# A change to a kernel

A Trainium2 kernel in raw Bass. Each change is traced through the code before it is run; then its result is given, and at the end why.

## The inputs

From the reference program:

~~~python
kernel_name = 'mk_pixart_resid_d2_seqx_r4_0a0f34'
~~~

The reference program's inputs, by name, type and shape:

~~~text
x: float32 [8, 256, 256]
ctx_1024: float32 [8, 120, 256]
condB_tau: float32 [8]
fside_BxS2_0: float32 [8, 120]
L0_xcond_Wq: float32 [256, 256]
L0_xcond_bq: float32 [256]
L0_xcond_Wk: float32 [256, 256]
L0_xcond_bk: float32 [256]
L0_xcond_Wv: float32 [256, 256]
L0_xcond_bv: float32 [256]
L0_xcond_Wo: float32 [256, 256]
L0_xcond_bo: float32 [256]
L0_ffn_ln1_g: float32 [256]
L0_ffn_ln1_b: float32 [256]
L0_ffn_ln2_g: float32 [256]
L0_ffn_ln2_b: float32 [256]
L0_ffn_wq: float32 [256, 256]
L0_ffn_bq: float32 [256]
L0_ffn_wk: float32 [256, 256]
L0_ffn_bk: float32 [256]
L0_ffn_wv: float32 [256, 256]
L0_ffn_bv: float32 [256]
L0_ffn_wo: float32 [256, 256]
L0_ffn_bo: float32 [256]
L0_ffn_gate_w: float32 [256, 8]
L0_ffn_gate_b: float32 [8]
L0_ffn_w1: float32 [8, 256, 1024]
L0_ffn_b1: float32 [8, 1024]
L0_ffn_w2: float32 [8, 1024, 256]
L0_ffn_b2: float32 [8, 256]
L1_xcond_Wq: float32 [256, 256]
L1_xcond_bq: float32 [256]
L1_xcond_Wk: float32 [256, 256]
L1_xcond_bk: float32 [256]
L1_xcond_Wv: float32 [256, 256]
L1_xcond_bv: float32 [256]
L1_xcond_Wo: float32 [256, 256]
L1_xcond_bo: float32 [256]
L1_ffn_Wc: float32 [256, 32, 4]
L1_ffn_bc: float32 [32, 4]
L1_ffn_W1: float32 [32, 4, 256, 32]
L1_ffn_b1: float32 [32, 4, 32]
L1_ffn_W2: float32 [32, 4, 256, 32]
L1_ffn_b2: float32 [32, 4, 256]
~~~

## The kernel

This version passes the check below. Parts that the changes do not touch are left out, as marked.

~~~python
from contextlib import ExitStack
import concourse.bass as bass
from concourse import mybir
from concourse.alu_op_type import AluOpType as ALU
F32 = mybir.dt.float32
BF = mybir.dt.bfloat16
I32 = mybir.dt.int32
U32 = mybir.dt.uint32
ACT = mybir.ActivationFunctionType
AX = mybir.AxisListType
NT = 16
NB = 8
CK = 120
CAP = 2048
NTILE = 23
EPS = 1e-5
QP = (0, 0, 0, 1, 1, 2)
KP = (0, 1, 2, 0, 1, 0)
T_KEYS = ((-3.01, -2.92, -2.8), (), (-3.03, -2.92, -2.8))
T_CROSS = (-3.7, -3.4, -2.95, -2.75, -2.5, -2.25)
# ... lines 21 to 27 stand in the diff
T_BEFORE = (-4.8, -3.95)
T_LOADS = (-3.2, -1.5, -0.5, 0.5, 1.0, 1.6)
T_WEIGHTS = (13.3, 13.6, 13.9, 14.2, 14.4, 14.6, 14.8, 15.1, 15.4)
V_BQ, V_BK = (0, 4, 8), (2, 6, 10)
V_G1, V_B1, V_G2, V_B2 = 12, 14, 16, 18
V_TAU, V_BC, V_BM1, V_BF1, V_GB = 20, 28, 29, 61, 125
C_DESC, C_K128, C_J, C_TIE, C_TRI, C_BASE, C_E, C_P, C_TOK = 0, 8, 24, 47, 79, 143, 151, 159, 160
def layer(n):
    return n // NB
def cross(n):
    return layer(n) != 1
def units(n):
# ... lines 40 to 44 left out
def pipeline(first, count, others):
# ... lines 46 to 48 left out
    def task(times, *segments):
        tasks.append([times, list(segments), 0])
    for n in range(first, first + count):
        m, L = n - first, layer(n)
        e = EARLY[m] if m < 3 else m
        def at(times):
            return [(e if times[0] < -2 else m) + t for t in times]
        if cross(n):
            task(at(T_KEYS[L]), [("kp", n)], [("ks", n), ("vp", n)], [("kr", n), ("kd", n)])
            task(at(T_CROSS), [("na", n, 0)], [("nb", n, 0)], [("zt", n)], [("qp", n)], [("qs", n)], [("qd", n), ("of", n)])
        else:
            task(at(T_SELF), [("na", n, 0)], [("nb", n, 0), ("na", n, 1)], [("nb", n, 1)], [("zt", n)], [("qp", n)],
                 [("qs", n), ("kp", n)], [("qd", n), ("ks", n)], [("kr", n), ("kd", n), ("vp", n), ("of", n)])
        per = 4 if cross(n) else 8
        segments = []
        for qt in range(2):
            for u in range(per):
# ... lines 66 to 72 stand in the diff
        if L == 2:
            task(at(T_FRONT), [("na", n, 3)], [("nb", n, 3)], [("ft", n)], [("fw", n)], [("fm", n)], [("fp", n)])
    for times, segments in others:
        task(times, *segments)
    tasks.sort(key=lambda t: t[0][0])
    out = []
# ... lines 79 to 87 left out
    for n in range(first, first + count):
        m, U = n - first, units(n)
        for h in range(2 * U):
            if h % 2 == 0:
                out.append(("sc", n, h // 2))
            elif h > 1:
                out.append(("pv", n, h // 2 - 1))
            sides(m + (h + 1) / (2 * U))
        out.append(("pv", n, U - 1))
    for k in range(48):
        sides(count + k / 8)
# ... lines 99 to 102 left out
def order():
    out = [("in", 0), ("a0",), ("tb", 0)]
    out += pipeline(0, 16, [
        (T_LOADS, [[("ld", i)] for i in range(6)]),
        ((NB + 2.5,), [[("w3",)]]),
        (T_WEIGHTS, [[("ew", k)] for k in range(9)])])
# ... lines 109 to 119 left out
    for b in range(NB):
        t = max(NB + T_GATHER[0] + T_GATHER[1] * b, b + T_FRONT[-1] + 0.1)
        others.append(([t, t + T_GATHER[1] / 2], [[("gp", b, 0), ("gc", b, 0, 0), ("gc", b, 0, 1)],
                                                  [("gp", b, 1), ("gc", b, 1, 0), ("gc", b, 1, 1)]]))
    out += pipeline(16, 8, others)
    out += [("ex",), ("e1", 0)]
    for b in range(4):
        if b + 1 < 4:
            out.append(("e1", b + 1))
        out += [("e2", b, q) for q in range(8)]
# ... lines 130 to 143 left out
def count(what, *key):
    return NO[what][key]
class Ring:
    def __init__(self, size, users):
        self.of, self.free = {}, {}
        users = list(users)
        for k, (step, left) in enumerate(users):
            self.of[step] = k % size
            self.free[step] = users[k - size][1] if k >= size else None
# ... lines 153 to 160 stand in the diff
        elif what == "gl":
            yield s, ("gate", 7 * (key[0] - 8) + 1)
        elif what == "gr":
            yield s, ("rank", 5 * (key[0] - 8) + 2)
        elif what == "ft":
            yield s, ("f_turned", 2 * (key[0] - 16) + 1)
        elif what == "fw":
            yield s, ("perm0", key[0] - 15)
        elif what == "fp":
            yield s, ("perm_turned", key[0] - 15)
        elif what == "cnt":
            yield s, ("rows_of", 1)
        elif what == "ro":
            yield s, ("zt_done", NO["ro"][tuple(key)])
        elif what == "be":
            yield (*s, 0), ("mid_a", key[0] + 1)
            yield (*s, 1), ("mid_b", key[0] + 1)
        elif what == "e1":
            yield s, ("up", key[0] + 1)
        elif what == "e2":
            yield s, ("down", 8 * key[0] + key[1] + 1)
        elif what == "tu":
            yield s, ("turned_b" if key[0] % 2 else "turned_a", key[0] // 2 + 1)
SPLIT = {s: k for k, s in enumerate(s for s in STEPS if s[0] in ("qp", "kp"))}
UNIT = {s[1:]: k for k, s in enumerate(s for s in STEPS if s[0] == "sc")}
BANKS = Ring(3, bank_users())
def score_users():
    for what, *key in STEPS:
        s = (what, *key)
        if what == "sc":
            yield s, (("exp", UNIT[tuple(key)] + 1),)
        elif what == "fi":
            yield s, (("up_a", key[0] + 1), ("up_b", key[0] + 1))
        elif what == "gp":
            yield s, (("sorted_a" if key[1] == 0 else "sorted_b", 2 * key[0] + 2),)
        elif what == "cm" and key[0] % 2 == 0:
            yield s, (("added", key[0] // 2 + 1),)
PAIRS = Ring(2, score_users())
NORM = {s[1:]: k for k, s in enumerate(s for s in STEPS if s[0] == "na")}
HT = Ring(2, [(s, ("logits", s[1] - 7) if s[0] == "gt" else ("choice", s[1] - 15)) for s in STEPS if s[0] in ("gt", "ft")])
class Gate:
    def __init__(self, engine, sems):
        self.engine, self.sems, self.passed = engine, sems, {}
    def wait_ge(self, name, value):
        if self.passed.get(name, 0) < value:
            self.engine.wait_ge(self.sems[name], value)
            self.passed[name] = value
    def free(self, signal):
        if signal is not None:
            self.wait_ge(*signal)
SPLITS = list(SPLIT)
LOW = {(s[0][0] + "p", s[1]): k for k, s in enumerate(s for s in STEPS if s[0] in ("qs", "ks"))}
NB_AT = {s[1:]: k + 1 for k, s in enumerate(s for s in STEPS if s[0] == "nb")}
Z_STEPS = [s[1] for s in STEPS if s[0] == "zt"]
def build(nc, D, out, stack):
# ... lines 216 to 221 stand in the diff
    ov = out.rearrange("(t p) d -> p t d", p=128)
    ibv = ib.rearrange("(a b) o -> a (b o)", b=128)
    base = nc.sbuf_base + (-nc.sbuf_base) % 64
    def at(name, shape, dt, off):
        return nc.alloc_sbuf_tensor_at(name, shape, dt, offset=off)
    def size(shape, dt):
# ... lines 228 to 231 left out
    class Area:
        def __init__(self, start, end=nc.sbuf_usable_end):
            self.p, self.end = start, end
        def new(self, name, shape, dt=F32):
            t = at(name, shape, dt, self.p)
            self.p += size(shape, dt)
            assert self.p <= self.end, (name, self.p, self.end)
            return t
        def ring(self, name, count, shape, dt=F32):
            return [self.new(f"{name}{i}", shape, dt) for i in range(count)]
    def over(ap, n, d):
        return ap.unsqueeze(d).broadcast_to([*ap.shape[:d], n, *ap.shape[d:]])
# ... lines 244 to 253 left out
    st = g0.ring("st", 3, [128, 2, 6])
    mvs = g0.ring("mv", 3, [128, 8])
# ... lines 256 to 259 left out
    hT = g0.ring("ghT", 2, [128, 2, 256])
    pos = g0.new("pos", [128, NT], I32)
    posf = g0.new("posf", [128, NT])
    ohb = g0.ring("ohb", 2, [128, 3, 8], BF)
    mx = g0.new("mx", [128, 2])
    rk = g0.new("rk", [128, 2, 8])
    carry = g0.ring("carry", 2, [128, 8])
    Wb = g0.ring("W_", 2, [128, 2560])
# ... lines 268 to 271 left out
    U = nc.alloc_psum_tensor("U", [128, 512], F32)
    MB = [nc.alloc_psum_tensor(f"MB{i}", [128, 512], F32) for i in range(3)]
    class Attention:
        def __init__(self, tag, ksw):
            s, m = Area(s_at, r_at), Area(r_at, r_end)
            self.ctx = Area(r_end - 8192, r_end).new(f"ctx{tag}", [128, 2, NB * CK])
# ... lines 278 to 289 stand in the diff
            self.rq = m.ring(f"rq{tag}_", 2, [128, 2, 256])
            self.sp3 = m.ring(f"sp{tag}_", 4, [128, 3, 2, 256], BF)
            self.stacks = m.new(f"QK{tag}", [128, 4, 4096 + 16 * ksw], BF)
            self.Qs = [self.stacks[:, i, 0:4096].rearrange("p (h n) -> p h n", h=16) for i in range(4)]
            self.Ks = [self.stacks[:, i, 4096:].rearrange("p (h n) -> p h n", h=16) for i in range(4)]
            self.ksw = ksw
            self.Va = m.ring(f"Va{tag}_", 4, [128, 1 if ksw == CK else 2, 16, 32])
            self.P = m.ring(f"P{tag}_", 3, [128, 1024])
# ... lines 298 to 301 left out
    def att(n):
        return AA if n < 16 else AB
# ... lines 304 to 331 left out
    zt = ma.ring("zt", 3, [128, 256])
    mzT = ma.ring("mzT", 2, [128, 2, 128])
    mid = ma.new("mid", [128, 1024])
    mdT = ma.new("mdT", [128, 8, 128])
    yt = ma.ring("yt", 3, [128, 256])
# ... lines 337 to 346 left out
    Yz = fz.ring("Yz", 2, [128, 2, 256])
    z01 = at("z01", [128, NT, 2, 256], BF, y_at)
    BD = [at(f"BD{i}", [128, 8, 4, 64], F32, y_at + 8192 * i) for i in range(2)]
    c2 = ta.new("c2", [128, 2, 128])
    Tmp = ta.ring("etmp", 2, [128, 8, 64])
    Yn = ta.ring("Yn", 2, [128, 2, 256])
    names = ("idb va delta tb na nb split_m v_done max_done mh recip o_scaled resid gate rank cnt rows_of own up_b mid_b "
# ... lines 354 to 364 stand in the diff
    def bank(*step):
        return MB[BANKS.of[step]]
    def pair(*step):
        return PS[PAIRS.of[step]]
    def tag(n):
        return "a" if n < 16 else "b"
# ... lines 371 to 374 left out
    def z_of(n):
        return count("zt", n) - 1
    def landed(what, n):
        per = {"q": 96, "k": 96, "m": 16, "r": 16}[what]
        uses = n // 4 + 1
        if what == "r":
            uses = len([s for s in STEPS if s[0] == "kr" and s[1] <= n and s[1] % 4 == n % 4 and s[1] not in range(12, 16)])
        return f"d_{what}{n % 4}", per * uses
    def ended(n):
        return "pv", UNIT[n, units(n) - 1] + 1
    def split_landed(k):
        what, n = SPLITS[k]
        return landed(what[0], n)
    def norm_io(n, i):
# ... lines 389 to 391 left out
        if i == 0:
            ready = ((f"d_x{b}", 16), ("resid", NO["p2"].get((n - 8,), 0)), ("back", b + 1))[layer(n)]
        else:
            ready = (None, ("nb", NORM[n, 0] + 1), ("resid", NO["p2"].get((n,), 0)), ("resid", NO["p2"].get((n,), 0)))[i]
        if (i == 0 and cross(n)) or i == 1:
            z = att(n).z[z_of(n) % 2]
# ... lines 398 to 405 left out
    def tensor(e):
        g = Gate(e, sems)
        def z_turn(n):
            z, b = att(n).z[z_of(n) % 2], bank("zt", n)
# ... lines 410 to 415 left out
            i.then_inc(sems["z_t"], 1)
        def project_in(what, n):
# ... lines 418 to 422 left out
            else:
                rhs, cols = A.zT[z_of(n) % 2], 256
                g.wait_ge("z_turned", z_of(n) + 1)
# ... lines 426 to 431 left out
            i.then_inc(sems["proj"], 1)
        def values_in(n):
# ... lines 434 to 445 left out
            i.then_inc(sems["v_t"], 1)
        def maxima(n, u):
            A, b = att(n), bank("mx", n, u)
# ... lines 449 to 455 left out
            g.free(BANKS.free["mx", n, u])
# ... lines 457 to 459 left out
            i.then_inc(sems["mx"], 1)
        def max_turn(n):
            A, b = att(n), bank("mt", n)
            g.wait_ge("idb", 1)
            g.wait_ge("mh", 4 * (n + 1))
            g.free(BANKS.free["mt", n])
            for qt in range(2):
                i = e.matmul(b[0:32, 128 * qt:128 * qt + 128], A.Mh[(2 * n + qt) % 4][:, :], idb[:, :], start=True, stop=True)
            i.then_inc(sems["mt"], 1)
        def scores(n, u):
            A, ps = att(n), pair("sc", n, u)
# ... lines 471 to 473 left out
            for signal in PAIRS.free["sc", n, u] or ():
                g.free(signal)
            for m, (half, gg, j) in enumerate(place(n, u)):
                for kt in range(tiles):
                    c, h = 256 * (tiles * m + kt), 2 * (4 * gg + j) + half
                    i = e.matmul(ps[0:keys, c:c + 256], K[0:101, h, keys * kt:keys * kt + keys], Q[0:101, h, :],
                                 start=True, stop=True)
            i.then_inc(sems["sc"], 1)
        def values(n, u):
            A, unit = att(n), UNIT[n, u]
            V, p = A.Va[n % 4], A.P[unit % 3]
            keys, tiles = (CK, 1) if cross(n) else (128, 2)
            g.wait_ge("v_done", count("vp", n))
            g.wait_ge("exp", unit + 1)
            g.wait_ge("u_copied", 2 * n + place(n, u)[0][0])
            for m, (half, gg, j) in enumerate(place(n, u)):
                for kt in range(tiles):
                    c = 256 * (tiles * m + kt)
# ... lines 492 to 507 stand in the diff
            g.free(BANKS.free["p2", n])
            for tt in range(2):
                for half in range(2):
                    i = e.matmul(b[:, 256 * tt:256 * tt + 256], o[:, half, 128 * tt:128 * tt + 128], W.o[:, half, :],
                                 start=half == 0, stop=half == 1)
            i.then_inc(sems["p2"], 1)
        def gate_turn(n):
            b = bank("gt", n)
            g.wait_ge("nb", NB_AT[n, 2])
            g.free(BANKS.free["gt", n])
# ... lines 518 to 521 left out
            i.then_inc(sems["gt"], 1)
        def gate_logits(n):
            b, h = bank("gl", n), hT[HT.of["gt", n]]
            g.wait_ge("d_gw", 16)
            g.wait_ge("g_turned", n - 7)
            g.free(BANKS.free["gl", n])
# ... lines 528 to 530 left out
            i.then_inc(sems["logits"], 1)
        def gate_rank(n):
            b, o = bank("gr", n), ohb[n % 2]
# ... lines 534 to 536 left out
            g.free(BANKS.free["gr", n])
            e.matmul(b[:, 0:24], lo[:, 0, :], o[:, :, :], start=True, stop=False)
            for tt in range(2):
                i = e.matmul(b[:, 8 * tt + 8:24], lo[:, 1, :], over(o[:, tt, :], 2 - tt, 1), start=False, stop=tt == 1)
            i.then_inc(sems["gr"], 1)
        def table():
            b = bank("cnt")
            g.wait_ge("d_i", 16)
            g.free(BANKS.free["cnt",])
            e.transpose(b[:, 0:128], ids[:, :], idf[:, :]).then_inc(sems["table"], 1)
        def tile_in(j):
            b = bank("ro", j)
            g.wait_ge(f"d_z{j % 3}", 16 * (j // 3 + 1))
            g.free(BANKS.free["ro", j])
            for k in range(2):
                i = e.transpose(b[:, 128 * k:128 * k + 128], zt[j % 3][:, 128 * k:128 * k + 128], idf[:, :])
            i.then_inc(sems["ztr"], 1)
        expert = {}
        def tile_up(j):
# ... lines 556 to 566 left out
            i.then_inc(sems["up_mm"], 1)
        def tile_turn(j):
            for h in range(2):
# ... lines 570 to 574 left out
                i.then_inc(sems["mid_t"], 1)
        def tile_down(j):
# ... lines 577 to 583 left out
            i.then_inc(sems["down_mm"], 1)
        def front_turn(n):
# ... lines 586 to 591 left out
            i.then_inc(sems["ft"], 1)
        def front_choice(n):
# ... lines 594 to 599 left out
            i.then_inc(sems["choice"], 1)
        def perm_turn(n):
# ... lines 602 to 606 left out
            i.then_inc(sems["pt"], 1)
        def sort(b, k):
# ... lines 609 to 615 left out
            for r in range(4):
                if r >= 2:
                    g.wait_ge("gp", done + r - 1)
# ... lines 619 to 625 left out
                i.then_inc(sems["gp"], 1)
        def sets_up(b):
            m = bank("e1", b)
# ... lines 629 to 631 left out
            g.free(BANKS.free["e1", b])
# ... lines 633 to 638 left out
            i.then_inc(sems["e1"], 1)
        def sets_down(b, q):
            m, bd = bank("e2", b, q), BD[b % 2]
            g.wait_ge(f"d_v2{(0, 1, 2, 0)[b]}", 32 if b in (0, 3) else 16)
            g.wait_ge("relu", b + 1)
            g.free(BANKS.free["e2", b, q])
# ... lines 645 to 647 left out
            i.then_inc(sems["e2"], 1)
        def turn(m):
            b = bank("tu", m)
            g.wait_ge("down", 32)
            g.free(BANKS.free["tu", m])
# ... lines 653 to 655 left out
            i.then_inc(sems["turn"], 1)
        def combine(m):
            half, ps = m % 2, pair("cm", m - m % 2)
            g.wait_ge("turned_b" if m % 2 else "turned_a", m // 2 + 1)
            if half == 0:
                for signal in PAIRS.free["cm", m] or ():
                    g.free(signal)
            for n in range(2):
                j = 2 * half + n
# ... lines 665 to 671 stand in the diff
        for what, *key in STEPS:
            if what in does:
                does[what](*key)
    def scalar(e):
        g = Gate(e, sems)
        def turned(b, dst, step, scale=None, bias=None):
# ... lines 678 to 684 left out
        def z_turn(n):
            k = z_of(n)
            g.wait_ge("z_t", k + 1)
            if k >= 2:
                before = Z_STEPS[k - 2]
                if cross(before):
                    g.wait_ge("proj", SPLIT["qp", before] + 1)
                else:
                    g.wait_ge("v_t", count("vp", before))
            norm = (V_G1, V_B1) if layer(n) == 1 else ()
            turned(bank("zt", n), att(n).zT[k % 2], n, *norm).then_inc(sems["z_turned"], 1)
        def project_in(what, n):
            A, b, k, L = att(n), bank(what, n), SPLIT[what, n], layer(n)
            cols = CK if what == "kp" and cross(n) else 256
            hi, f32 = A.sp3[k % 4][:, 0, :, 0:cols], A.tq[k % 2][:, :, 0:cols]
            if what == "qp" and cross(n):
                g.wait_ge("tb", 2 if L == 0 else 4)
# ... lines 702 to 706 left out
            g.wait_ge("proj", k + 1)
            for dst in (hi, f32):
                if dst is f32:
                    g.wait_ge("split_r", k - 1)
                    g.wait_ge("delta", 4 if n < 16 else 8)
                for half in range(2):
                    src = b[:, 256 * half:256 * half + cols]
                    if what == "qp" and cross(n):
                        i = e.activation(dst[:, half, :], src, ACT.Identity, bias=A.tb[:, half, n % NB:n % NB + 1],
                                         scale=vcol(V_TAU + n % NB))
                    else:
                        i = e.activation(dst[:, half, :], src, ACT.Identity,
                                         bias=vcol((V_BQ if what == "qp" else V_BK)[L] + half))
            i.then_inc(sems["split_f"], 1)
        def max_turn(n):
            g.wait_ge("mt", n + 1)
            if n >= 2:
                g.wait_ge(*landed("m", n - 2))
            e.activation(att(n).mT[n % 2][:, :], bank("mt", n)[0:32, 0:256], ACT.Identity).then_inc(sems["max_turned"], 1)
        def scores(n, u):
            unit = UNIT[n, u]
            keys, p, ps = CK if cross(n) else 128, att(n).P[unit % 3], pair("sc", n, u)
            g.wait_ge("sc", unit + 1)
            g.wait_ge("pv", unit - 2)
            e.activation(p[0:keys, :], ps[0:keys, :], ACT.Exp, scale=0.25).then_inc(sems["exp"], 1)
        def values(n, u):
            half, gg, j = place(n, u)[-1]
# ... lines 734 to 740 stand in the diff
            g.wait_ge("gt", n - 7)
            g.free(HT.free["gt", n])
            turned(bank("gt", n), hT[HT.of["gt", n]], n, V_G2, V_B2).then_inc(sems["g_turned"], 1)
        def tile_in(j):
            b = bank("ro", j)
            g.wait_ge("ztr", j + 1)
            g.wait_ge("up_mm", j - 1)
# ... lines 748 to 751 left out
        def tile_up(j):
            g.wait_ge("mid_t", 2 * j)
            g.wait_ge("up_mm", j + 1)
            e.activation(mid[:, 0:512], pair("fi", j)[:, 0:512], ACT.Identity).then_inc(sems["up_a"], 1)
        def tile_turn(j):
            g.wait_ge("cnt", 10)
            v = e.value_load(te[0:1, j:j + 1], min_val=0, max_val=7)
            g.wait_ge("down_mm", j)
            g.wait_ge("mid_t", 2 * j + 1)
# ... lines 761 to 764 left out
        def front_turn(n):
            b = n - 16
            g.wait_ge("ft", b + 1)
            g.free(HT.free["ft", n])
            turned(bank("ft", n), hT[HT.of["ft", n]], n).then_inc(sems["f_turned"], 1)
            e.activation(z01[:, two(b), 0, :], Yz[n % 2][:, :, :], ACT.Identity).then_inc(sems["f_turned"], 1)
        def front_choice(n):
            b = n - 16
            g.wait_ge("choice", b + 1)
            e.activation(perm[:, 8 * b:8 * b + 8, :], bank("fw", n)[:, 0:256].rearrange("p (n t) -> p n t", t=32),
                         ACT.Identity, bias=vcol(V_BC)).then_inc(sems["perm0"], 1)
        def perm_turn(n):
            g.wait_ge("pt", n - 15)
            e.activation(pT[:, two(n - 16), :], bank("fp", n)[:, 0:256].rearrange("p (t s) -> p t s", t=2),
                         ACT.Identity).then_inc(sems["perm_turned"], 1)
        def sort(b, k, c):
            if k == 0:
                g.wait_ge("gp", 4 * count("gp", b, k))
                g.wait_ge("pv", len(UNIT))
                dst = G[:, k, :, 8 * b:8 * b + 8].rearrange("p s (t a c) -> p c a t s", a=2, c=2)
                src = pair("gp", b, k)[:, :].rearrange("p (c a t s) -> p c a t s", c=2, a=2, t=2)
                e.activation(dst[:, c], src[:, c], ACT.Identity).then_inc(sems["sorted_a"], 1)
        def sets_up(b):
            g.wait_ge("bd0", 2)
            g.wait_ge("e2", 8 * (b - 1))
# ... lines 790 to 793 left out
        def turn(m):
            if m % 2 == 0:
                g.wait_ge("comb", m - 1)
                g.wait_ge("turn", m + 1)
# ... lines 798 to 800 left out
                "sc": scores, "pv": values, "gt": gate_turn, "ro": tile_in, "fi": tile_up, "be": tile_turn,
# ... lines 802 to 805 left out
    def vector(e):
# ... lines 807 to 810 left out
        def ones_and_delta(A, t):
# ... lines 812 to 815 left out
            e.tensor_copy(A.dsp[:, 0, :], A.dr).then_inc(sems["delta"], 1)
            g.wait_ge("delta", k + 1)
            e.tensor_tensor(A.dr1, A.dr, A.dsp[:, 0, :], ALU.subtract).then_inc(sems["delta"], 1)
            g.wait_ge("delta", k + 2)
            e.tensor_copy(A.dsp[:, 1, :], A.dr1).then_inc(sems["delta"], 1)
            g.wait_ge("delta", k + 3)
            e.tensor_tensor(A.dsp[:, 2, :], A.dr1, A.dsp[:, 1, :], ALU.subtract).then_inc(sems["delta"], 1)
        def second_attention():
            g.wait_ge("down_mm", NTILE)
            ones_and_delta(AB, "b")
        def query_bias(L):
            g.wait_ge("d_vec", 16)
            for half in range(2):
                e.tensor_scalar(att(8 * L).tb[:, half, :], vec[:, V_TAU:V_TAU + 8], vcol(V_BQ[L] + half), None,
                                ALU.mult).then_inc(sems["tb"], 1)
        def norm_stats(n, i):
            k = NORM[n, i]
            r = k % 3
            src, _, ready = norm_io(n, i)
            g.wait_ge(*ready)
            g.wait_ge("nb", k - 2)
            for t in range(2):
                e.bn_stats(st[r][:, t, :], src[t]).then_inc(sems["na"], 1)
# ... lines 839 to 843 left out
        def norm_apply(n, i):
            k = NORM[n, i]
            r = k % 3
            src, dst, _ = norm_io(n, i)
            if (i == 0 and cross(n)) or i == 1:
                g.wait_ge("z_t", z_of(n) - 1)
# ... lines 850 to 856 left out
            for t in range(2):
                o = e.tensor_scalar(dst[t], src[t], mv[r][:, t, 0:1], rs[r][:, t:t + 1], ALU.subtract, ALU.mult)
            o.then_inc(sems["nb"], 1)
        def split_mid(what, n):
            A, k = att(n), SPLIT[what, n]
# ... lines 862 to 864 left out
        def values_in(n):
            A, W, b = att(n), LW[layer(n)], bank("vp", n)
# ... lines 867 to 870 left out
            g.wait_ge("v_t", count("vp", n))
# ... lines 872 to 876 left out
        def maxima(n, u):
            A, b = att(n), bank("mx", n, u)
            heads, keys = (4, CK) if cross(n) else (2, 256)
            qt, h0 = u // (16 // heads), u % (16 // heads) * heads
            g.wait_ge("mx", count("mx", n, u))
            if h0 == 0:
                g.wait_ge("mh", 2 * (2 * n + qt - 1))
            e.tensor_reduce(A.nm[qt][:, h0:h0 + heads], b[:, 0:heads * keys].rearrange("p (h s) -> p h s", h=heads),
                            AX.X, ALU.max, negate=True).then_inc(sems["max_done"], 1)
        def max_split(n, qt):
            A, k = att(n), 2 * n + qt
            mh, nm = A.Mh[k % 4], A.nm[qt]
            heads = 4 if cross(n) else 2
            g.wait_ge("max_done", count("mx", n, (qt + 1) * (16 // heads) - 1))
            g.wait_ge("mt", n - 1)
            e.tensor_copy(mh[:, 0:16], nm[:, :]).then_inc(sems["mh"], 1)
            g.wait_ge("mh", 2 * k + 1)
# ... lines 894 to 906 stand in the diff
            g.wait_ge("p2", count("p2", n))
            e.tensor_tensor(res, res, bank("p2", n)[:, :].rearrange("p (t d) -> p t d", t=2),
                            ALU.add).then_inc(sems["resid"], 1)
        def gate_logits(n):
            b, lg, k = n - 8, oh[:, two(n - 8), :], 7 * (n - 8)
            g.wait_ge("d_vec", 16)
            g.wait_ge("d_cst", 16)
            g.wait_ge("logits", b + 1)
            e.tensor_tensor(lg, bank("gl", n)[:, 0:16].rearrange("p (t e) -> p t e", e=8),
                            over(vec[:, V_GB:V_GB + 8], 2, 1), ALU.add).then_inc(sems["gate"], 1)
            g.wait_ge("gate", k + 1)
            e.tensor_reduce(mx[:, :], lg, AX.X, ALU.max).then_inc(sems["gate"], 1)
            g.wait_ge("gate", k + 2)
            e.tensor_tensor(lg, lg, over(mx[:, :], 8, 2), ALU.is_equal).then_inc(sems["gate"], 1)
            g.wait_ge("gate", k + 3)
            e.tensor_tensor(lg, lg, over(cst[:, C_DESC:C_DESC + 8], 2, 1), ALU.mult).then_inc(sems["gate"], 1)
            g.wait_ge("gate", k + 4)
            e.tensor_reduce(mx[:, :], lg, AX.X, ALU.max).then_inc(sems["gate"], 1)
            g.wait_ge("gate", k + 5)
            e.tensor_tensor(lg, lg, over(mx[:, :], 8, 2), ALU.is_equal).then_inc(sems["gate"], 1)
            g.wait_ge("gate", k + 6)
            g.wait_ge("ohb0", 2)
            g.wait_ge("gr", b - 1)
            e.tensor_copy(ohb[b % 2][:, 0:2, :], lg).then_inc(sems["gate"], 1)
        def gate_rank(n):
            b, lg, k = n - 8, oh[:, two(n - 8), :], 5 * (n - 8)
            old = carry[(b - 1) % 2][:, :] if b else cst[:, C_BASE:C_BASE + 8]
            m = bank("gr", n)
            g.wait_ge("gr", b + 1)
            g.wait_ge("rank", k)
            e.tensor_tensor(rk[:, :, :], m[:, 0:16].rearrange("p (t e) -> p t e", e=8), over(old, 2, 1),
# ... lines 938 to 940 left out
            e.tensor_tensor(rk[:, :, :], rk[:, :, :], lg, ALU.mult).then_inc(sems["rank"], 1)
# ... lines 942 to 945 left out
        def table():
            p = cst[:, C_P:C_P + 1]
            g.wait_ge("p2", 16)
# ... lines 949 to 957 left out
            e.tensor_tensor(tri[:, :, :], over(nt[:, :], 8, 1), cst[:, C_TRI:C_TRI + 64].rearrange("p (a b) -> p a b", a=8),
                            ALU.mult).then_inc(sems["cnt"], 1)
# ... lines 960 to 979 left out
            e.tensor_tensor(ep[:, :], ep[:, :], bex[:, :], ALU.mult).then_inc(sems["cnt"], 1)
            g.wait_ge("cnt", 15)
            e.tensor_reduce(col[:, 1:2], ep[:, :], AX.X, ALU.add).then_inc(sems["cnt"], 1)
            e.tensor_scalar(col[:, 2:3], col[:, 0:1], CAP / 128, p, ALU.mult, ALU.add).then_inc(sems["cnt"], 1)
# ... lines 984 to 989 left out
            g.wait_ge("table", 1)
            e.tensor_copy(rows_of[:, :], bank("cnt")[:, 0:NTILE]).then_inc(sems["rows_of"], 1)
        def own_rows():
            e.tensor_scalar(offs[:, :], bex[:, :], 128.0, None, ALU.mult).then_inc(sems["own"], 1)
# ... lines 994 to 996 left out
            e.tensor_tensor(rka[:, :, :], oh[:, :, :], over(offs[:, :], NT, 1), ALU.mult).then_inc(sems["own"], 1)
# ... lines 998 to 1004 left out
        def tile_up(j):
            g.wait_ge("mid_t", 2 * j)
            g.wait_ge("up_mm", j + 1)
            e.tensor_copy(mid[:, 512:1024], pair("fi", j)[:, 512:1024]).then_inc(sems["up_b"], 1)
        expert = {}
        def tile_turn(j):
            g.wait_ge("cnt", 10)
            expert[j] = e.value_load(te[0:1, j:j + 1], min_val=0, max_val=7)
            g.wait_ge("down_mm", j)
            g.wait_ge("mid_t", 2 * j + 2)
# ... lines 1015 to 1018 left out
        def tile_down(j):
            g.wait_ge("d_b2", 16)
            g.wait_ge(f"d_y{j % 3}", 16 * (j // 3))
            g.wait_ge("down_mm", j + 1)
# ... lines 1023 to 1032 left out
        def front_max(n):
# ... lines 1034 to 1036 left out
            e.tensor_tensor(pc, pc, over(cst[:, C_TIE:C_TIE + 32], 8, 1), ALU.add).then_inc(sems["perm"], 1)
# ... lines 1038 to 1040 left out
            e.tensor_tensor(pc, pc, over(gmx[:, :], 32, 2), ALU.is_equal).then_inc(sems["perm"], 1)
        def sort(b, k, c):
            if k == 1:
                g.wait_ge("gp", 4 * count("gp", b, k))
                g.wait_ge("pv", len(UNIT))
                dst = G[:, k, :, 8 * b:8 * b + 8].rearrange("p s (t a c) -> p c a t s", a=2, c=2)
                src = pair("gp", b, k)[:, :].rearrange("p (c a t s) -> p c a t s", c=2, a=2, t=2)
                e.tensor_copy(dst[:, c], src[:, c]).then_inc(sems["sorted_b"], 1)
        def sets_up(b):
            g.wait_ge("p2", 24)
            g.wait_ge("offset", 24)
            g.wait_ge("relu", b - 1)
            g.wait_ge("e1", b + 1)
            e.tensor_tensor(Tmp[b % 2][:, :, :], bank("e1", b)[:, :].rearrange("p (q n) -> p q n", q=8),
                            over(vec[:, V_BM1 + 8 * b:V_BM1 + 8 * b + 8], 64, 2), ALU.add).then_inc(sems["up"], 1)
        def sets_down(b, q):
            s = 4 * (8 * b + q)
            g.wait_ge("d_c2", 16)
            g.wait_ge("e2", 8 * b + q + 1)
            e.tensor_tensor(G[:, :, s:s + 4, :], bank("e2", b, q)[:, :].rearrange("p (k s n) -> p k s n", k=2, s=4),
                            over(c2[:, :, s:s + 4], 64, 3), ALU.add).then_inc(sems["down"], 1)
        def turn(m):
            if m % 2:
                g.wait_ge("comb", m - 1)
                g.wait_ge("turn", m + 1)
                e.tensor_copy(Yn[m % 2][:, :, :], bank("tu", m)[:, :].rearrange("p (n d) -> p n d", n=2)
                              ).then_inc(sems["turned_b"], 1)
        def combine(m):
            if m % 2:
                t = m // 2
                g.wait_ge("comb", m + 1)
# ... lines 1072 to 1081 left out
    def gpsimd(e):
# ... lines 1083 to 1111 left out
        def offset(n):
# ... lines 1113 to 1115 left out
            e.tensor_tensor(res, res, over(LW[layer(n)].bo, 2, 1), ALU.add).then_inc(sems["offset"], 1)
        def add_y(n):
            b = n - 8
            g.wait_ge("resid", count("p2", n))
# ... lines 1120 to 1127 left out
        def table():
# ... lines 1129 to 1132 left out
        def fetch(j):
# ... lines 1134 to 1136 left out
            e.indirect_dma_start(zt[j % 3][:, :], None, hb, at_).then_inc(sems[f"d_z{j % 3}"], 16)
        def tile_in(j):
            if j + 3 < NTILE:
                g.wait_ge("ztr", j + 1)
# ... lines 1141 to 1147 left out
        def front_turn(n):
            b = n - 16
            zz = Yz[n % 2]
            g.wait_ge("ft", b + 1)
# ... lines 1152 to 1162 left out
        does = {"in": constants, "ld": loads, "na": norm_stats, "qp": lambda n: split_rest("qp", n),
                "kp": lambda n: split_rest("kp", n), "qs": lambda n: split_low("qp", n), "ks": lambda n: split_low("kp", n),
                "of": offset, "xy": add_y, "gs": scatter, "cnt": table, "fe": fetch, "ro": tile_in, "bg": gather_back,
                "ft": front_turn, "fw": front_choice, "ex": clear}
# ... lines 1167 to 1169 left out
    def sync(e):
# ... lines 1171 to 1173 left out
        def load_weights(L):
            e.dma_start(LW[L].all[:, :], D[f"W{L}"]).then_inc(sems[f"d_W{L}"], 16)
        def first_loads(_):
            e.dma_start(vec[:, 0:133], D["vec"]).then_inc(sems["d_vec"], 16)
            load_x(0)
            e.dma_start(idf[:, :], D["idf"]).then_inc(sems["d_idf"], 16)
            load_weights(0)
        def attention_loads(A, t, delta):
            e.dma_start(A.dr, D["delta"]).then_inc(sems[f"d_delta_{t}"], 16)
            e.dma_start(A.ctx[:, :, :], D["ctx"]).then_inc(sems[f"d_ctx_{t}"], 16)
            e.dma_start(A.stacks[96:99, :, 0:4096], ones[0:3, :].rearrange("p (s n) -> p s n", s=4)
                        ).then_inc(sems[f"d_ones_{t}"], 16)
            e.dma_start(A.stacks[99:101, :, 4096:], ones[0:2, 0:64 * A.ksw].rearrange("p (s n) -> p s n", s=4)
                        ).then_inc(sems[f"d_ones_{t}"], 16)
# ... lines 1188 to 1194 stand in the diff
        def second_attention():
            g.wait_ge("down_mm", NTILE)
            g.wait_ge("ysum", NTILE)
            for i in range(3):
                g.wait_ge(f"d_y{i}", 16 * len(range(i, NTILE, 3)))
            g.wait_ge("own", 6)
            attention_loads(AB, "b", 8)
        def loads(i):
            if i < 4:
                load_x(i + 2)
            elif i == 4:
                load_x(6)
                load_x(7)
                e.dma_start(gw[:, :, :], D["gw"]).then_inc(sems["d_gw"], 16)
                e.dma_start(cst[:, :], D["cst"]).then_inc(sems["d_cst"], 16)
# ... lines 1210 to 1214 left out
        def send(what, n):
            k = SPLIT[what + "p", n]
            cols = CK if what == "k" and cross(n) else 256
            dst, parts = (att(n).Qs, QP) if what == "q" else (att(n).Ks, KP)
            b3 = att(n).sp3[k % 4]
            if n >= 4:
                g.wait_ge(*ended(n - 4))
            g.wait_ge("split_l", LOW[what + "p", n] + 1)
            for i, p in enumerate(parts):
                e.dma_start(dst[n % 4][16 * i:16 * i + 16, :, 0:cols], b3[:, p, :, 0:cols]).then_inc(sems[f"d_{what}{n % 4}"], 16)
        def key_rows(n):
# ... lines 1226 to 1229 left out
            if cross(n):
                g.wait_ge(f"d_dsx_{tag(n)}", 48)
                src, cols = over(att(n).dsx[:, n % NB, :], 16, 1), CK
            else:
                src, cols = ones[3:6, 0:4096].rearrange("p (h n) -> p h n", h=16), 256
            e.dma_start(att(n).Ks[n % 4][96:99, :, 0:cols], src).then_inc(sems[f"d_r{n % 4}"], 16)
        def max_rows(n):
            if n >= 4:
                g.wait_ge(*ended(n - 4))
            g.wait_ge("max_turned", n + 1)
            e.dma_start(att(n).Qs[n % 4][99:101, :, :], att(n).mT[n % 2][:, :]).then_inc(sems[f"d_m{n % 4}"], 16)
        def values(n, u):
# ... lines 1242 to 1252 stand in the diff
            g.wait_ge("v_done", count("vp", 7))
            load_weights(2)
        def rows_out(n):
            g.wait_ge("nb", NB_AT[n, 2])
            e.dma_start(hv[:, two(n - 8), :], y[:, two(n - 8), :]).then_inc(sems["d_h"], 16)
        def expert_weights(k):
            if k < 8:
                if k == 0:
                    g.wait_ge("z_t", z_of(15) + 1)
                    g.wait_ge("v_t", count("vp", 15))
# ... lines 1263 to 1269 left out
                e.dma_start(w1[:, k, :, :], D["mw1"][k]).then_inc(sems["d_w1"], 16)
            else:
                g.wait_ge(*ended(15))
                for i in range(8):
                    e.dma_start(w2[:, i, :, :], D["mw2"][i]).then_inc(sems["d_w2"], 16)
        def table():
            g.wait_ge("p2", 16)
            g.wait_ge("offset", 16)
            e.dma_start(b2[:, :, :], D["b2"]).then_inc(sems["d_b2"], 16)
# ... lines 1279 to 1281 left out
        def choice_weights():
            e.dma_start(wc[:, :, :], D["wc"]).then_inc(sems["d_wc"], 16)
        def set_weights():
            g.wait_ge("pv", len(UNIT))
            e.dma_start(v1[:, :, :, :], D["v1"]).then_inc(sems["d_v1"], 16)
            for q in (0, 24):
                e.dma_start(v2[:, q:q + 8, :], D["v2"][:, q:q + 8, :]).then_inc(sems["d_v20"], 16)
        def last_weights():
            g.wait_ge("p2", 24)
            g.wait_ge("offset", 24)
            g.wait_ge("v_done", count("vp", 23))
            e.dma_start(c2[:, :, :], D["c2"]).then_inc(sems["d_c2"], 16)
            g.wait_ge("sorted_a", 16)
            g.wait_ge("sorted_b", 16)
            for b in (1, 2):
                e.dma_start(v2[:, 8 * b:8 * b + 8, :], D["v2"][:, 8 * b:8 * b + 8, :]).then_inc(sems[f"d_v2{b}"], 16)
        def combine(m):
            t = m // 2
            if m % 4 == 3:
# ... lines 1301 to 1307 stand in the diff
            if what in does:
                does[what](*key)
        g.wait_ge("d_out", 128)
    with nc.Block() as block:
        block.tensor(tensor)
        block.scalar(scalar)
# ... lines 1314 to 1316 left out
def program(nc, D, out):
    with ExitStack() as stack:
        build(nc, D, out, stack)
def _layouts(i):
    import numpy as np
    f = np.float32
    A = {}
    A["x"] = np.ascontiguousarray(i["x"]).reshape(2048, 256)
    A["ctx"] = np.ascontiguousarray(
        i["ctx_1024"].reshape(960, 256).T.reshape(2, 128, 960).transpose(1, 0, 2))
    A["delta"] = np.ascontiguousarray(i["fside_BxS2_0"])
    A["idf"] = np.eye(128, dtype=f)
    def cols(w):
        return w.reshape(-1, 2, 8, 16).transpose(0, 1, 3, 2).reshape(-1, 256)
    def kin(w):
        return w.reshape(2, 128, -1).transpose(1, 0, 2).reshape(128, -1)
    def rows(w):
        return w.reshape(2, 2, 4, 16, 256).transpose(2, 3, 1, 0, 4).reshape(128, -1)
    def bc(v):
        return np.broadcast_to(v.reshape(1, -1), (128, v.size))
    def hv(v):
        return v.reshape(2, 8, 16).transpose(2, 1, 0).reshape(128, 2)
    def dv(v):
        return v.reshape(-1, 128).T
# ... lines 1341 to 1347 left out
                         i[n + "_bq"], i[n + "_bk"], i[n + "_bv"], i[n + "_bo"]))
    vec = []
    for l, (q, k, v, o, bq, bk, bv, bo) in enumerate(sets):
        A[f"W{l}"] = np.ascontiguousarray(np.concatenate(
            [kin(cols(q)), kin(cols(k)), kin(v), rows(o), bc(bv), bc(bo)], axis=1))
        vec += [hv(bq), hv(bk)]
# ... lines 1354 to 1371 stand in the diff
    A["mw2"] = np.ascontiguousarray(i["L0_ffn_w2"].reshape(8, 8, 128, 256).transpose(0, 2, 1, 3))
    A["wc"] = np.ascontiguousarray(i["L1_ffn_Wc"].reshape(2, 128, 128).transpose(1, 0, 2))
    A["v1"] = np.ascontiguousarray(i["L1_ffn_W1"].reshape(128, 2, 128, 32).transpose(2, 1, 0, 3))
    A["v2"] = np.ascontiguousarray(
        i["L1_ffn_W2"].reshape(32, 4, 256, 32).transpose(1, 3, 0, 2).reshape(128, 32, 256))
    A["c2"] = np.ascontiguousarray(i["L1_ffn_b2"].reshape(128, 2, 128).transpose(2, 1, 0))
    k = np.arange
    A["cst"] = np.ascontiguousarray(np.concatenate([
        bc((8 - k(8)).astype(f)), bc((128 * k(16)).astype(f)),
        bc(k(NTILE).astype(f)), bc(np.linspace(0.0, 1e-6, 32, dtype=f)), bc(np.tril(np.ones((8, 8), f))),
        bc((CAP * k(8)).astype(f)), bc(k(8).astype(f)), k(128).reshape(128, 1).astype(f),
        k(2048).reshape(16, 128).T.astype(f)], axis=1))
    one = np.concatenate([np.triu(np.ones((128, 128), np.uint32), 1), np.ones((128, 128), np.uint32)], axis=1) * 0x3F80
    A["lo"] = np.ascontiguousarray(one[:, 0::2] + one[:, 1::2] * 65536).astype(np.uint32).view(f)
    A["vec"] = np.ascontiguousarray(np.concatenate(vec, axis=1))
    return A
def kernel(**inputs):
    import numpy as np
    import concourse.bacc as bacc
    from concourse.bass_utils import run_bass_kernel_spmd as run
    i = {k: np.asarray(v) for k, v in inputs.items()}
    nc = bacc.Bacc("TRN2", target_bir_lowering=False, num_devices=1)
    A = _layouts(i)
    arrays = {f"in_{k}": v for k, v in A.items()}
    D = {k: nc.dram_tensor(f"in_{k}", v.shape, mybir.dt.from_np(v.dtype), kind="ExternalInput").ap()
         for k, v in A.items()}
    o = nc.dram_tensor("out_0", (2048, 256), F32, kind="ExternalOutput").ap()
    program(nc, D, o)
    r = run(nc, [arrays], core_ids=[0])
    return r.results[0]["out_0"].reshape(8, 256, 256)
~~~

## The check

Each version is built for the chip and then run in the instruction-level simulator with its race detector on. The run must end, and the outputs must be finite and agree with the reference within bounds. A version can fail by a data race, a semaphore race, a deadlock, NaN or inf, wrong values, a read of memory that it has not written, or a refusal by the build. The simulator fills memory that was never written with NaN and refuses most reads of bytes that still belong to an earlier tile.

## Change 1, to the kernel above

~~~diff
--- before.py
+++ after.py
@@ -21,7 +21,7 @@
 T_SELF = (-3.95, -3.63, -3.61, -3.13, -2.78, -2.58, -2.33, -2.15)
 EARLY = (0, 0.213, 0.9)
 T_MAX = ((-1.75, -0.312), (-1.57, -0.55), (-1.75, -0.312))
-T_PROJECT = ((1.44, 1.82, 2.56), (1.28, 1.49, 1.66), (1.4, 1.65, 2.03))
+T_PROJECT = ((1.44, 1.62, 1.9, 2.5), (1.28, 1.4, 1.56, 1.7), (1.4, 1.55, 1.8, 2.1))
 T_AFTER = (2.1, 2.35, 2.67, 2.85, 3.35, 3.45)
 T_FRONT = (2.1, 2.35, 2.6, 2.85, 3.1, 3.35)
 T_GATHER = (-0.0149, 0.25)
@@ -66,7 +66,7 @@
                 segments.append(([("mh", n, 0)] if qt and u == 0 else []) + [("mx", n, qt * per + u)])
         segments += [[("mh", n, 1)], [("mt", n)]]
         task(at(even(2 * per + 3, *T_MAX[L])), *segments)
-        task(at(T_PROJECT[L]), [("p0", n)], [("p1", n)], [("p2", n)])
+        task(at(T_PROJECT[L]), [("p0", n)], [("pb", n)], [("p1", n)], [("p2", n)])
         if L == 1:
             task(at(T_AFTER), [("na", n, 2), ("xy", n)], [("nb", n, 2), ("hs", n)], [("gt", n)], [("gl", n)], [("gr", n)],
                  [("gs", n)])
@@ -153,8 +153,8 @@
 def bank_users():
     for what, *key in STEPS:
         s = (what, *key)
-        if what in ("zt", "mx", "mt", "p1", "p2", "gt", "vp"):
-            yield s, ({"zt": "z_turned", "mx": "max_done", "mt": "max_turned", "p1": "o_scaled", "p2": "resid",
+        if what in ("zt", "mx", "mt", "p2", "gt", "vp"):
+            yield s, ({"zt": "z_turned", "mx": "max_done", "mt": "max_turned", "p2": "resid",
                        "gt": "g_turned", "vp": "v_done"}[what], NO[what][tuple(key)])
         elif what in ("qp", "kp"):
             yield s, ("split_f", SPLIT[s] + 1)
@@ -216,6 +216,7 @@
     hb = nc.dram_tensor("hb", (2048, 256), F32, kind="Internal").ap()
     ib = nc.dram_tensor("ib", (8 * CAP, 1), F32, kind="Internal").ap()
     yb = nc.dram_tensor("yb", (NTILE * 128, 256), F32, kind="Internal").ap()
+    lb = [nc.dram_tensor(f"lb{i}", (128, 32), F32, kind="Internal").ap() for i in range(2)]
     ones, lo_ap = D["ones"].bitcast(BF), D["lo"].bitcast(BF)
     xv = D["x"].rearrange("(t p) d -> p t d", p=128)
     hv = hb.rearrange("(t p) d -> p t d", p=128)
@@ -278,12 +279,12 @@
             self.tb = s.new(f"tb{tag}", [128, 2, 8])
             self.dsx = s.new(f"dsx{tag}", [3, NB, CK], BF)
             self.Ub = s.ring(f"Ub{tag}_", 2, [128, 2, 2, 256])
-            both = [(s.new(f"O{tag}_{i}", [128, 2, 256]), s.new(f"L{tag}_{i}", [64, 64])) for i in range(2)]
-            self.O, self.Lr = [b[0] for b in both], [b[1] for b in both]
+            self.O = s.ring(f"O{tag}_", 2, [128, 2, 256])
+            self.Lr = s.ring(f"L{tag}_", 2, [128, 32])
+            self.Lb = s.ring(f"Lb{tag}_", 2, [128, 2, 256])
             self.nm = s.ring(f"nm{tag}_", 2, [128, 16])
             self.Mh = s.ring(f"Mh{tag}_", 4, [128, 32], BF)
             self.mT = s.ring(f"mT{tag}_", 2, [32, 256], BF)
-            self.sel = s.new(f"sel{tag}", [64, 2, 4, 128])
             self.z = m.ring(f"z{tag}_", 2, [128, 2, 256])
             self.zT = m.ring(f"zT{tag}_", 2, [128, 2, 256])
             self.tq = m.ring(f"tq{tag}_", 2, [128, 2, 256])
@@ -354,11 +355,12 @@
              "ysum back fz perm sorted_b up down turned_b added "
              "z_turned split_f max_turned exp u_copied g_turned zt_done up_a mid_a f_turned perm0 perm_turned sorted_a "
              "relu turned_a mhalf ohb0 rs split_r split_l offset xy y0 fr fl bd0 "
-             "z_t proj v_t mx mt sc pv p1 p2 gt logits gr table ztr up_mm mid_t down_mm ft choice pt gp e1 e2 turn comb "
+             "z_t proj v_t mx mt sc pv p2 gt logits gr table ztr up_mm mid_t down_mm ft choice pt gp e1 e2 turn comb "
              "d_vec d_idf d_W0 d_W1 d_W2 d_gw d_cst d_lo d_zero d_h d_s d_w1 d_w2 d_i d_b2 d_wc d_v1 d_c2 d_out").split()
     names += [f"d_x{i}" for i in range(8)] + [f"d_g{i}" for i in range(8)] + [f"d_v2{b}" for b in range(3)]
     names += [f"d_{w}{i}" for w in "qkrm" for i in range(4)] + [f"d_{w}{i}" for w in "zy" for i in range(3)]
-    names += ["d_o0", "d_o1"] + [f"d_{w}_{t}" for w in ("delta", "ctx", "ones", "dsx", "sel") for t in "ab"]
+    names += [f"d_{w}{i}" for w in ("l", "lw", "lb", "o") for i in range(2)]
+    names += [f"d_{w}_{t}" for w in ("delta", "ctx", "ones", "dsx") for t in "ab"]
     sems = {name: stack.enter_context(nc.semaphore(f"s_{name}")) for name in names}
     def vcol(i):
         return vec[:, i:i + 1]
@@ -492,16 +494,6 @@
                     i = e.matmul(U[32 * j:32 * j + 32, 256 * gg:256 * gg + 256], V[0:keys, kt, 8 * half + 4 * gg + j, :],
                                  p[0:keys, c:c + 256], start=kt == 0, stop=kt == tiles - 1)
             i.then_inc(sems["pv"], 1)
-        def sums_out(n):
-            A, b = att(n), bank("p1", n)
-            g.wait_ge(f"d_sel_{tag(n)}", 16)
-            g.wait_ge("recip", count("p0", n))
-            g.free(BANKS.free["p1", n])
-            for half in range(2):
-                for k in range(4):
-                    i = e.matmul(b[:, 256 * half + 64 * k:256 * half + 64 * k + 64], A.sel[:, half, k, :], A.Lr[n % 2][:, :],
-                                 start=True, stop=True)
-            i.then_inc(sems["p1"], 1)
         def project_out(n):
             o, W, b = att(n).O[n % 2], LW[layer(n)], bank("p2", n)
             g.wait_ge("o_scaled", count("p1", n))
@@ -665,7 +657,7 @@
                 i = e.matmul(ps[32 * j:32 * j + 32, 0:256], perm[:, 2 * m + n, :], Yn[m % 2][:, n, :], start=True, stop=True)
             i.then_inc(sems["comb"], 1)
         does = {"zt": z_turn, "qp": lambda n: project_in("qp", n), "kp": lambda n: project_in("kp", n), "vp": values_in,
-                "mx": maxima, "mt": max_turn, "sc": scores, "pv": values, "p1": sums_out, "p2": project_out,
+                "mx": maxima, "mt": max_turn, "sc": scores, "pv": values, "p2": project_out,
                 "gt": gate_turn, "gl": gate_logits, "gr": gate_rank, "cnt": table, "ro": tile_in, "fi": tile_up,
                 "be": tile_turn, "se": tile_down, "ft": front_turn, "fw": front_choice, "fp": perm_turn, "gp": sort,
                 "e1": sets_up, "e2": sets_down, "tu": turn, "cm": combine}
@@ -734,7 +726,8 @@
             if (gg, j) == (1, 3):
                 g.wait_ge("pv", UNIT[n, u] + 1)
                 if half == 0 and n >= 2:
-                    g.wait_ge(f"d_o{n % 2}", 32 * (n // 2))
+                    g.wait_ge(f"d_l{n % 2}", 16 * (n // 2))
+                    g.wait_ge(f"d_o{n % 2}", 16 * (n // 2))
                 e.activation(att(n).Ub[n % 2][:, :, half, :], U[:, :].rearrange("p (g q) -> p g q", g=2),
                              ACT.Identity).then_inc(sems["u_copied"], 1)
         def gate_turn(n):
@@ -894,13 +887,13 @@
             e.tensor_tensor(mh[:, 16:32], nm[:, :], mh[:, 0:16], ALU.subtract).then_inc(sems["mh"], 1)
         def sums_inverse(n):
             l = att(n).Lr[n % 2]
-            g.wait_ge(f"d_o{n % 2}", 32 * (n // 2 + 1))
+            g.wait_ge(f"d_l{n % 2}", 16 * (n // 2 + 1))
             e.reciprocal(l[:, :], l[:, :]).then_inc(sems["recip"], 1)
         def sums_out(n):
             o = att(n).O[n % 2]
-            g.wait_ge("p1", count("p1", n))
-            e.tensor_tensor(o[:, :, :], o[:, :, :], bank("p1", n)[:, :].rearrange("p (h q) -> p h q", h=2),
-                            ALU.mult).then_inc(sems["o_scaled"], 1)
+            g.wait_ge(f"d_o{n % 2}", 16 * (n // 2 + 1))
+            g.wait_ge(f"d_lb{n % 2}", 32 * (n // 2 + 1))
+            e.tensor_tensor(o[:, :, :], o[:, :, :], att(n).Lb[n % 2][:, :, :], ALU.mult).then_inc(sems["o_scaled"], 1)
         def project_out(n):
             res = (x if cross(n) else y)[:, two(n % NB), :]
             g.wait_ge("offset", count("of", n))
@@ -1188,7 +1181,6 @@
             g.wait_ge("delta", delta)
             for i in range(3):
                 e.dma_start(A.dsx[i:i + 1, :, :], A.dsp[:, i, :]).then_inc(sems[f"d_dsx_{t}"], 16)
-            e.dma_start(A.sel[:, :, :, :], D["sel"]).then_inc(sems[f"d_sel_{t}"], 16)
         def first_attention():
             attention_loads(AA, "a", 4)
             load_x(1)
@@ -1242,11 +1234,19 @@
             A = att(n)
             half, gg, j = place(n, u)[-1]
             if (half, gg, j) == (1, 1, 3):
-                ub, s = A.Ub[n % 2], sems[f"d_o{n % 2}"]
+                ub = A.Ub[n % 2]
                 g.wait_ge("p2", n - 1)
                 g.wait_ge("u_copied", 2 * (n + 1))
-                e.dma_start(A.Lr[n % 2][:, :], ub[1:128:32, :, :, :].rearrange("p g h q -> p (g h q)")).then_inc(s, 16)
-                e.dma_start(A.O[n % 2][:, :, :], ub[0:128:2, :, :, :].rearrange("p g h q -> p g (h q)")).then_inc(s, 16)
+                e.dma_start(A.Lr[n % 2][:, :], ub[1:128:32, :, :, :].rearrange("p g h q -> p (g h q)")).then_inc(sems[f"d_l{n % 2}"], 16)
+                e.dma_start(A.O[n % 2][:, :, :], ub[0:128:2, :, :, :].rearrange("p g h q -> p g (h q)")).then_inc(sems[f"d_o{n % 2}"], 16)
+        def sums_store(n):
+            g.wait_ge("recip", n + 1)
+            e.dma_start(lb[n % 2], att(n).Lr[n % 2][:, :]).then_inc(sems[f"d_lw{n % 2}"], 16)
+        def sums_spread(n):
+            g.wait_ge(f"d_lw{n % 2}", 16 * (n // 2 + 1))
+            src = lb[n % 2].rearrange("(j g a) c -> g j (a c)", j=4, g=2)
+            for gg in range(2):
+                e.dma_start(att(n).Lb[n % 2][gg:128:2, :, :], over(src[gg], 16, 1)).then_inc(sems[f"d_lb{n % 2}"], 16)
         def third_weights():
             g.wait_ge("p2", 8)
             g.wait_ge("offset", 8)
@@ -1301,7 +1301,7 @@
                 g.wait_ge("added", t + 1)
                 e.dma_start(ov[:, t - 1:t + 1, :], x[:, t - 1:t + 1, :]).then_inc(sems["d_out"], 16)
         does = {"in": first_loads, "a0": first_attention, "a2": second_attention, "ld": loads, "qd": lambda n: send("q", n),
-                "kd": lambda n: send("k", n), "kr": key_rows, "mt": max_rows, "pv": values, "w3": third_weights,
+                "kd": lambda n: send("k", n), "kr": key_rows, "mt": max_rows, "pv": values, "p0": sums_store, "pb": sums_spread, "w3": third_weights,
                 "hs": rows_out, "ew": expert_weights, "cnt": table, "se": tile_down, "wc": choice_weights,
                 "wt": set_weights, "ex": last_weights, "cm": combine}
         for what, *key in STEPS:
@@ -1354,18 +1354,7 @@
     vec += [dv(i["L0_ffn_ln1_g"]), dv(i["L0_ffn_ln1_b"]), dv(i["L0_ffn_ln2_g"]), dv(i["L0_ffn_ln2_b"]),
             bc(i["condB_tau"]), i["L1_ffn_bc"].reshape(128, 1),
             i["L1_ffn_b1"].reshape(32, 128).T, i["L0_ffn_b1"].reshape(64, 128).T, bc(i["L0_ffn_gate_b"])]
-    sel = np.zeros((2, 4, 2, 4, 4, 16, 2), f)
-    for h in range(2):
-        for j in range(4):
-            for g in range(2):
-                for q in range(4):
-                    sel[h, j, g, q, j, :, g] = 1.0
     A["ones"] = np.repeat(np.array([0x3F803F80, 0], np.uint32), 3).repeat(8192).reshape(6, 8192).view(f)
-    S = np.zeros((4, 2, 2, 4, 2, 4, 128), f)
-    for h in range(2):
-        for q in range(4):
-            S[:, :, h, q, h, q, :] = sel[h, :, :, q].reshape(4, 2, 128)
-    A["sel"] = np.ascontiguousarray(S.reshape(64, 2, 4, 128))
     A["gw"] = np.ascontiguousarray(kin(i["L0_ffn_gate_w"]).reshape(128, 2, 8))
     A["b2"] = np.ascontiguousarray(bc(i["L0_ffn_b2"].reshape(-1)).reshape(128, 8, 256))
     A["mw1"] = np.ascontiguousarray(i["L0_ffn_w1"].reshape(8, 2, 128, 1024).transpose(0, 2, 1, 3))
~~~

### Trace

1. Hunks in order.
   - `T_PROJECT` gets four times per layer.
   - The project task gains a `("pb", n)` segment between `p0` and `p1`.
   - `bank_users` drops `p1`, so the three `MB` banks rotate over fewer users.
   - DRAM `lb[0..1]` of (128, 32) is added.
   - In the `s` area, `Lr` becomes [128, 32], the `Lb` ring [128, 2, 256] appears and `sel` goes; `nm`, `Mh` and `mT` move.
   - Semaphore `p1` and the two `d_sel` go; `d_l`, `d_lw`, `d_lb` come, two each.
   - TensorE loses `sums_out`.
   - ScalarE waits on `d_l` and `d_o`, 16 per use.
   - VectorE `sums_inverse` waits `d_l`; `sums_out` waits `d_o` and `d_lb` and multiplies by `Lb`.
   - The sync queue loses the `sel` load, splits the two DMAs onto two semaphores, and gains `sums_store` (`p0`) and `sums_spread` (`pb`).
   - The host `sel` array goes.

2. Schedule. `len(times)` is four and there are four segments in all three layers. For layer 0, p2 of n is at m+2.5; the sync queue's last `pv` of n, at the end of that item's loop near m+1, does `g.wait_ge("p2", n - 1)`, needing p2 of n-2 at m+0.5. That is earlier. Across the layer border: p0(7) 8.44, pb(7) 8.62, p1(7) 8.9, p0(8) 9.28, pb(8) 9.4, p2(7) 9.5, p1(8) 9.56, p2(8) 9.7. Each kind keeps the order of n, so `recip` n+1 equals `count("p0", n)`. `w3` at 10.5 wants p2 ≥ 8, reached at 9.5.

3. Does the tie in layer 2 deadlock? p2 is at m+2.1, and `T_FRONT` starts `("na", n, 3)` also at 2.1. That step waits on `resid` with `NO["p2"][n]`, which VectorE itself increments in its p2 step; were `na` emitted first, VectorE would wait on itself. Both times are the same sum m+2.1, so they fall due together. `tasks.sort(key=lambda t: t[0][0])` puts the project task (m+1.4) ahead of the front task (m+2.1). The body of `sides` is left out; any walk of the sorted list yields p2 first. This remains a small residual risk. In layer 1, 1.7 precedes `T_AFTER` 2.1.

4. Layout of the sums. `ub[1:128:32]` gives 4 partitions of 1024, 4096 elements, which fill 128 × 32 exactly. The flat index is 1024j + 512g + 256h + q, so the row is 32j + 16g + a with a = (256h+q)/32. `"(j g a) c -> g j (a c)"` with j=4, g=2 leaves a=16, and a,c merge into 512 contiguous elements (h,q). `over(src[gg], 16, 1)` is [4, 16, 512]. The destination `Lb[gg:128:2]` is 64 partitions; number 16j+i gets sum (j, gg), landing on row 32j+2i+gg. `O` takes `ub[0:128:2]`, with source partition 32j+2i and group g going to row 2(16j+i)+g, the same. The old `sel` also set columns `[j, :, g]`. Values agree.

5. Operand legality. Source [4,16,512] and destination [64,2,256] both hold 32768 elements. The destination steps two partitions in dim 0 alone and later dims stay in the row, so it keeps the rule the Trainium skill gives that a DMA takes the partition from dim 0. The zero step is on the source, and the skill's DMA page allows a source to repeat. Each destination element is named once; gg=0 and gg=1 cover even and odd rows. `O` and `Lb` both start at partition 0 for VectorE.

6. Ordering inside one n. The `Lr` DMA increments `d_l`; `sums_inverse` waits 16·(n//2+1). For n=0: 16; n=2: 32; n=23: 192. Reciprocal increments `recip`; `sums_store` waits n+1 and writes `lb`, with `d_lw`. Is queue order leaned on for the DRAM read-back? No: `g.wait_ge(f"d_lw{n % 2}", 16 * (n // 2 + 1))` precedes the read, and the skill says only the completion semaphore orders two DMAs. Two spreads give 32 on `d_lb`, awaited as 32·(n//2+1): 32, 64, ... 384. VectorE also waits `d_o`, formerly covered by the shared 32 count.

7. Reuse at n+2.
   - `Ub[n%2]`: ScalarE for n=2 waits `d_l0` ≥ 16 and `d_o0` ≥ 16, both reads of n=0; for n=22, 176 and 176.
   - `Lr`, `O`: the sync queue waits p2 ≥ n-1, so p2(n-2) is finished; that matmul waited `o_scaled`, which followed `recip`. The store's read of `Lr` was awaited on the same queue by `sums_spread`.
   - `lb`: the old read ended with `d_lb`, awaited by VectorE before `o_scaled(n-2)`, hence before p2(n-2).
   - `Lb`: last read by `o_scaled(n-2)`, same chain.
   Each semaphore's next increment is issued only after the previous wait was met, so no wait can be met by a mix of two uses; in flight sharing happens only on `d_lb`, with its full 32 awaited.

8. Does the sync queue block itself? At `p0` it waits for VectorE's `p0`, which needs the sync queue's final `pv` of n, placed at m+1, before 1.28 at the earliest. At `pb` it waits its own earlier DMA. `p1` follows `pb`. All dependencies point back in the step order.

9. Removed TensorE block: its waits were `d_sel`, `recip` and the bank release. `project_out` still waits `o_scaled`, now downstream of `recip`. The banks: `Ring` recomputes each user's predecessor, and printed release signals are fired by the engine that reads the bank in that step, so a rotation without `p1` is consistent.

10. Space: `sel` 4096 and `L` 512 bytes leave; `Lb` 4096 and `Lr` 256 come. The area shrinks by 256 bytes.

11. Do moved buffers meet other tenants? The base of each overlay is left out. Printed loads that plausibly share it wait on p2 16 (`table`), or p2 24 (`last_weights`), after the last `Lb` read. For AB, the sync queue's `second_attention` waits `down_mm`, `ysum`, `d_y` and `own`; `nm`, `Mh`, `mT` of n=16 depend on sends issued after it.

12. Names: about 155 semaphores, under the 256 on the core, of which some are reserved. `sums_inverse` and `sums_out` stay on VectorE; no printed line still uses `sel` or `p1` as a semaphore.

13. Weighing. No fault is established. The riskiest new access is the DRAM round trip through `lb`, closed by the `d_lw` wait and, for reuse, by `g.wait_ge("p2", n - 1)`. The tie at 2.1 rests partly on an unseen loop, with the sort order in its favour. The forecast is that the version will pass.

Verdict before the run: it passes the check (chance of passing: 84 in 100).

### Result

The version deadlocked.

~~~text
DeadlockException: Deadlock detected!
simulate(): machine quiescent with 44 timeline(s) still parked — deadlock:
  core 0 I-10139: parked on SemWait { wait: SyncWait { sync_type: semaphore, id: 243, ant_name: Some("s_d_lb0"), wait_mode: sem_ge_imm, wait_value: Some(256), wait_reg: None }, receive_overhead_ns: 7 }
  core 0 I-12607: parked on SemWait { wait: SyncWait { sync_type: semaphore, id: 104, ant_name: Some("s_na"), wait_mode: sem_ge_imm, wait_value: Some(155), wait_reg: None }, receive_overhead_ns: 35 }
  core 0 I-13439: parked on SemWait { wait: SyncWait { sync_type: semaphore, id: 161, ant_name: Some("s_pv"), wait_mode: sem_ge_imm, wait_value: Some(96), wait_reg: None }, receive_overhead_ns: 0 }
  core 0 I-2402: parked on SemWait { wait: SyncWait { sync_type: semaphore, id: 111, ant_name: Some("s_o_scaled"), wait_mode: sem_ge_imm, wait_value: Some(15), wait_reg: None }, receive_overhead_ns: 29 }
[cut]
~~~

## Trying a fix

The message, which is cut, parks VectorE's p1 of n=14 on `d_lb0` 256 = 32·8 and TensorE's p2 of n=14 on `o_scaled` 15. `pv` 96 is `ended(15)`: 8·4 + 8·8 units, awaited on the sync queue by `expert_weights(8)`. Change 1 put `("pb", 14)` at 14+1.4 = 15.4, also the last time in `T_WEIGHTS`. The weight task starts at 13.3, the project task at 15.28, so the sort likely emits the weight step first. The spread then sits behind a wait for scores × values that TensorE issues only after p2(14), at 15.7. A repair can put pb(14) before that wait. Delaying the weight load to 15.5 does so and keeps the new projection times. `set_weights` waits similarly, but its time is left out; p2(22), at 8.1, follows the last `pv`.

~~~diff
--- before.py
+++ after.py
@@ -28,5 +28,5 @@
 T_BEFORE = (-4.8, -3.95)
 T_LOADS = (-3.2, -1.5, -0.5, 0.5, 1.0, 1.6)
-T_WEIGHTS = (13.3, 13.6, 13.9, 14.2, 14.4, 14.6, 14.8, 15.1, 15.4)
+T_WEIGHTS = (13.3, 13.6, 13.9, 14.2, 14.4, 14.6, 14.8, 15.1, 15.5)
 V_BQ, V_BK = (0, 4, 8), (2, 6, 10)
 V_G1, V_B1, V_G2, V_B2 = 12, 14, 16, 18
~~~

With eight units in item 15 the side steps advance by 1/16, so pb(14) falls due at 15.4375 and the weight step at 15.5. The spread is issued before the wait for `pv` 96, and p1, p2 and the remaining units can follow. No printed sync step from 15.5 to 16 is needed by those units. No count or space changes. The unseen time of `wt` and the untried second attention remain risks, so a pass is likely but not certain. Chance of passing: 84 in 100.

The patched version passed the check.

The run confirms that issuing the spread of n=14 before the `pv` wait cures the deadlock in the simulator; the patched version was not run on a chip. The change stays whole. Only the issue of the last weight loads moves later, and their wait for the end of n=15 is unchanged. The emission order rested on the left-out body of `sides`, and the judgement on `set_weights` on its left-out schedule time; the patched run showed no other fault.

## Why change 1 failed

An in-order queue that stops at a wait holds back each later DMA, including one on which the awaited count depends. The final `pv` of n=15 is appended only after `sides(16)`. Before the change, `p0` and `p1` used no sync step, so the same early wait held nothing that TensorE needed to reach that `pv`.

A chip would likely hang too (not run): the Trainium skill on debugging hangs lists an unsatisfiable set of semaphore waits as a cause.

The trace in hindsight. Step 8 went wrong. It asked whether the sync queue blocks itself, looked only at the `p0`, `pb` and `pv` handlers, and ended "All dependencies point back in the step order." For `expert_weights(8)` that is false: its wait is on a TensorE step emitted later than its own.

Listing the sync queue's neighbours of each new `pb` would have shown it, since 14 plus layer 1's new 1.4 equals the last entry of `T_WEIGHTS`. Step 3 had already worked through such a tie at 2.1, and the same sort key points to the weights step coming first here.

Steps 4 to 7, on layout, counts and reuse, survive a recount. Step 13 named the `lb` round trip as the main risk; the data path was sound, its place in the queue was not.

To carry over. When a change puts steps that another engine awaits onto an in-order issuing queue, list every wait that can come ahead of them on that queue, equal schedule times included, and check that none waits for a count that can be reached only after the new steps, whether through data or through another engine's own queue order.
